# Attention phase: PSUM banks 3 to 5 reassigned to the q/k/v projections and the probability transposes, with matching waits and slot order

A Trainium2 kernel in raw Bass, reviewed for correctness before it was run.

## The reference

~~~python
import numpy as np
import jax
import jax.numpy as jnp
def _softmax(x, axis=-1):
    return jax.nn.softmax(x, axis=axis)
def _gelu(x):
    return jax.nn.gelu(x, approximate=True)
def _silu(x):
    return jax.nn.silu(x)
def _sigmoid(x):
    return jax.nn.sigmoid(x)
def _layernorm(x, axis=-1, eps=1e-05):
    m = jnp.mean(x, axis=axis, keepdims=True)
    v = jnp.var(x, axis=axis, keepdims=True)
    return (x - m) / jnp.sqrt(v + eps)
def _scatter_add(tgt, idx, src, axis=0):
    return tgt.at[idx].add(src)
def _segment_sum(src, seg, n):
    return jax.ops.segment_sum(src, seg, n)
kernel_name = 'mk_macaron_d1_jaxref_r8_cac156'
def setup_inputs(seed: int=0):
    np.random.seed(seed)
    _w = jnp.asarray
    def _L0_attn_setup():
        import jax, jax.numpy as jnp
        import numpy as np
        B, M, D, H, K, V = (4, 256, 128, 16, 64, 64)
        key = jax.random.key(seed)
        ks = jax.random.split(key, 5)
        return {'x': jax.random.normal(ks[0], (B, M, D), dtype=jnp.float32), 'P_q': jax.random.normal(ks[1], (H, D, K), dtype=jnp.float32) * 0.02, 'P_k': jax.random.normal(ks[2], (H, D, K), dtype=jnp.float32) * 0.02, 'P_v': jax.random.normal(ks[3], (H, D, V), dtype=jnp.float32) * 0.02, 'P_o': jax.random.normal(ks[4], (H, D, V), dtype=jnp.float32) * 0.02}
    _L0_attn_in = _L0_attn_setup()
    def _L0_ffn_setup():
        import jax, jax.numpy as jnp
        import numpy as np
        B, S, H = (2, 256, 128)
        E, F, K = (64, 64, 8)
        G, TG = (8, 4)
        SCALE = 2.5
        F_SH = 64
        def _gate(x, gate_w, gate_bias):
            scores = jax.nn.sigmoid(x @ gate_w.T)
            sc = scores + gate_bias[None, :]
            T = x.shape[0]
            group_scores = jax.lax.top_k(sc.reshape(T, G, E // G), 2)[0].sum(-1)
            _, gidx = jax.lax.top_k(group_scores, TG)
            gmask = jnp.zeros((T, G), sc.dtype).at[jnp.arange(T)[:, None], gidx].set(1.0)
            smask = jnp.repeat(gmask, E // G, axis=1)
            masked = jnp.where(smask > 0, sc, -jnp.inf)
            _, tidx = jax.lax.top_k(masked, K)
            tw = jnp.take_along_axis(scores, tidx, axis=1)
            tw = tw / (tw.sum(-1, keepdims=True) + 1e-20)
            return (tidx, tw * SCALE)
        key = jax.random.key(seed)
        ks = jax.random.split(key, 9)
        def w(k, shape, fan_in):
            return jax.random.normal(k, shape, jnp.float32) / np.float32(np.sqrt(fan_in))
        return {'hidden_states': jax.random.normal(ks[0], (B, S, H), jnp.float32), 'gate_w': w(ks[1], (E, H), H), 'gate_bias': jax.random.normal(ks[2], (E,), jnp.float32) * 0.01, 'We_gate': w(ks[3], (E, H, F), H), 'We_up': w(ks[4], (E, H, F), H), 'We_down': w(ks[5], (E, F, H), F), 'Ws_gate': w(ks[6], (H, F_SH), H), 'Ws_up': w(ks[7], (H, F_SH), H), 'Ws_down': w(ks[8], (F_SH, H), F_SH)}
    _L0_ffn_in = _L0_ffn_setup()
    _d = {'L0_attn_x': _L0_attn_in['x'], 'L0_attn_P_q': _L0_attn_in['P_q'], 'L0_attn_P_k': _L0_attn_in['P_k'], 'L0_attn_P_v': _L0_attn_in['P_v'], 'L0_attn_P_o': _L0_attn_in['P_o'], 'L0_ffn_gate_w': _L0_ffn_in['gate_w'], 'L0_ffn_gate_bias': _L0_ffn_in['gate_bias'], 'L0_ffn_We_gate': _L0_ffn_in['We_gate'], 'L0_ffn_We_up': _L0_ffn_in['We_up'], 'L0_ffn_We_down': _L0_ffn_in['We_down'], 'L0_ffn_Ws_gate': _L0_ffn_in['Ws_gate'], 'L0_ffn_Ws_up': _L0_ffn_in['Ws_up'], 'L0_ffn_Ws_down': _L0_ffn_in['Ws_down']}
    _x0 = _d['L0_attn_x']
    _d['L0_attn_x'] = jax.random.normal(jax.random.fold_in(jax.random.key(seed), 1), (16, 256, 128), dtype=_x0.dtype)
    del _x0
    return _d
def reference(L0_attn_x, L0_attn_P_q, L0_attn_P_k, L0_attn_P_v, L0_attn_P_o, L0_ffn_gate_w, L0_ffn_gate_bias, L0_ffn_We_gate, L0_ffn_We_up, L0_ffn_We_down, L0_ffn_Ws_gate, L0_ffn_Ws_up, L0_ffn_Ws_down):
    def _L0_attn_ref(x, P_q, P_k, P_v, P_o):
        import jax, jax.numpy as jnp
        import numpy as np
        B, M, D, H, K, V = (4, 256, 128, 16, 64, 64)
        Q = jnp.einsum('bmd,hdk->bhmk', x, P_q)
        Kt = jnp.einsum('bmd,hdk->bhmk', x, P_k)
        Vt = jnp.einsum('bmd,hdv->bhmv', x, P_v)
        scale = 1.0 / jnp.sqrt(jnp.asarray(K, dtype=x.dtype))
        logits = jnp.einsum('bhmk,bhnk->bhmn', Q, Kt) * scale
        m = logits.shape[-1]
        causal = jnp.tril(jnp.ones((m, m), dtype=bool))
        logits = jnp.where(causal[None, None], logits, jnp.asarray(-jnp.inf, dtype=logits.dtype))
        weights = jax.nn.softmax(logits, axis=-1)
        o = jnp.einsum('bhmn,bhnv->bhmv', weights, Vt)
        y = jnp.einsum('bhmv,hdv->bmd', o, P_o)
        return y
    def _L0_ffn_ref(hidden_states, gate_w, gate_bias, We_gate, We_up, We_down, Ws_gate, Ws_up, Ws_down):
        import jax, jax.numpy as jnp
        import numpy as np
        B, S, H = (2, 256, 128)
        E, F, K = (64, 64, 8)
        G, TG = (8, 4)
        SCALE = 2.5
        F_SH = 64
        def _gate(x, gate_w, gate_bias):
            scores = jax.nn.sigmoid(x @ gate_w.T)
            sc = scores + gate_bias[None, :]
            T = x.shape[0]
            group_scores = jax.lax.top_k(sc.reshape(T, G, E // G), 2)[0].sum(-1)
            _, gidx = jax.lax.top_k(group_scores, TG)
            gmask = jnp.zeros((T, G), sc.dtype).at[jnp.arange(T)[:, None], gidx].set(1.0)
            smask = jnp.repeat(gmask, E // G, axis=1)
            masked = jnp.where(smask > 0, sc, -jnp.inf)
            _, tidx = jax.lax.top_k(masked, K)
            tw = jnp.take_along_axis(scores, tidx, axis=1)
            tw = tw / (tw.sum(-1, keepdims=True) + 1e-20)
            return (tidx, tw * SCALE)
        b, s, h = hidden_states.shape
        x = hidden_states.reshape(-1, h).astype(jnp.float32)
        tidx, tw = _gate(x, gate_w, gate_bias)
        T = x.shape[0]
        w_dense = jnp.zeros((T, E), tw.dtype).at[jnp.arange(T)[:, None], tidx].add(tw)
        def body(acc, ws):
            wg, wu, wdn, cw = ws
            hmid = jax.nn.silu(x @ wg) * (x @ wu)
            return (acc + cw[:, None] * (hmid @ wdn), None)
        y, _ = jax.lax.scan(body, jnp.zeros_like(x), (We_gate, We_up, We_down, w_dense.T))
        y = y.reshape(b, s, h)
        shared = jax.nn.silu(hidden_states @ Ws_gate) * (hidden_states @ Ws_up) @ Ws_down
        return y + shared
    x = L0_attn_x
    x = x + 0.5 * _L0_ffn_ref(_layernorm(x, axis=-1), L0_ffn_gate_w, L0_ffn_gate_bias, L0_ffn_We_gate, L0_ffn_We_up, L0_ffn_We_down, L0_ffn_Ws_gate, L0_ffn_Ws_up, L0_ffn_Ws_down)
    x = x + _L0_attn_ref(_layernorm(x, axis=-1), L0_attn_P_q, L0_attn_P_k, L0_attn_P_v, L0_attn_P_o)
    x = x + 0.5 * _L0_ffn_ref(_layernorm(x, axis=-1), L0_ffn_gate_w, L0_ffn_gate_bias, L0_ffn_We_gate, L0_ffn_We_up, L0_ffn_We_down, L0_ffn_Ws_gate, L0_ffn_Ws_up, L0_ffn_Ws_down)
    return x
_drawn_inputs = setup_inputs
def setup_inputs(seed=0):
    import zlib
    import numpy as np
    out = dict(_drawn_inputs(seed))
    spreads = {}
    factors = {'L0_attn_P_q': 6.67, 'L0_attn_P_k': 8.0}
    for name, (base, spread) in spreads.items():
        noise = np.random.default_rng([zlib.crc32(name.encode()), seed]).standard_normal(out[name].shape)
        drawn = base * np.exp(spread * noise) if base else spread * noise
        out[name] = jnp.asarray(drawn.astype(out[name].dtype))
    for name, factor in factors.items():
        out[name] = (out[name] * factor).astype(out[name].dtype)
    return out
~~~

## The kernel before

This version passed the check below.

Parts that the change does not touch are left out, as marked.

~~~python
from contextlib import ExitStack
import concourse.bass as bass
from concourse import mybir
F32 = mybir.dt.float32
F32R = mybir.dt.float32r
BF16 = mybir.dt.bfloat16
ALU = mybir.AluOpType
ACT = mybir.ActivationFunctionType
AX_X = mybir.AxisListType.X
P = 128
D = 128
E = 64
F = 64
NG = 8
TOPK_GROUPS = 4
PAIRS = E // 2
SLOTS = PAIRS + 1
H = 16
HD = 64
SEQ = 256
CT = 4
CHUNK = CT * P
SCALE = 2.5
LN_EPS = 1e-5
OFF = -3.0e38
TAKEN = -3.3e38
MASKED = -1.0e30
LEAD_F = 6
GROUP = 8
SPREAD = 4
PIECES_AFTER = {1: (9, 10, 11), 3: (12, 13, 14), 5: (15, 16, 17)}
LANDINGS = 6
SPLITS = {3: (3,), 4: (4,), 5: (5,), 8: (6,), 10: (7,), 11: (8,), 12: (9,), 13: (10,), 14: (11,),
          28: (12, 13, 14), 30: (15,), 31: (16,), 32: (17,)}
LEAD_A = 3
def weight_pieces(w, dr):
    pieces = []
    n = GROUP * P
    def add(hi, lo, src):
        rows, cols = hi.shape
        pieces.append((w["landing"][0:rows, len(pieces) % LANDINGS, 0:cols], hi, lo, src))
# ... lines 42 to 56 left out
def ffn(nc, tag, w, x_all, psum, mix_rows, load=None, out=None):
    NC = x_all.shape[1] // CT
    gate_bank, up_bank = psum[0:3], psum[3:6]
    acc, misc = psum[6], psum[7]
    with ExitStack() as ctx:
        def sb(name, shape, dt=F32):
            return ctx.enter_context(nc.sbuf_tensor(tag + name, shape, dt))
        def sem(name):
            return ctx.enter_context(nc.semaphore(tag + name))
# ... lines 66 to 113 left out
        GROUPS = PAIRS // SPREAD
        LN_STEPS = 3
        ROUTE_STEPS = 25
        MOMENTS, APPLY, TURN_XN, LOGITS, TURN_LOGITS, ROUTE_FROM, TURN_MIX = 6, 7, 9, 11, 13, 14, 27
        TURN_PO = (20, 22)
# ... lines 119 to 141 left out
        def _(pe):
            def turn_gw():
                pe.wait_ge(ident_ready, 1)
                pe.wait_ge(gw_landed, 16)
                nc.tensor.transpose(acc[:, 0:E], gw_raw[:, :], w["ident"][0:E, 0:E]).then_inc(gw_turned, 1)
            def turn_po(i):
                if i == 0:
# ... lines 149 to 152 left out
                for j in range(4):
                    mm = nc.tensor.transpose(misc[:, j * P:(j + 1) * P], po_raw[:, (4 * i + j) * P:(4 * i + j + 1) * P],
                                             w["ident"][:, :])
                mm.then_inc(po_turned, 1)
            def turn_xn(n):
                pe.wait_ge(ln_step, LN_STEPS * n + 3)
                for j in range(CT):
                    mm = nc.tensor.transpose(misc[:, j * P:(j + 1) * P], xn[:, j, :], w["ident"][:, :])
                mm.then_inc(xn_turned, 1)
            def logits(n):
                pe.wait_ge(xT_lo_done, n + 1)
# ... lines 164 to 166 left out
                for a, (wk, xt) in enumerate((("gw_hi", xT_hi), ("gw_lo", xT_hi), ("gw_hi", xT_lo))):
                    mm = nc.tensor.matmul(misc[:, :], w[wk][:, :], xt[:, half(n, CHUNK)],
                                          start=(a == 0), stop=(a == 2))
                mm.then_inc(logits_done, 1)
            def turn_logits(n):
                pe.wait_ge(score_done, 2 * n + 1)
                for j in range(CT):
                    mm = nc.tensor.transpose(misc[:, j * P:(j + 1) * P], yT[:, j * P:(j + 1) * P], w["ident"][:, :])
                mm.then_inc(logits_done, 1)
            def turn_mix(n):
                pe.wait_ge(route_step, ROUTE_STEPS * (n + 1))
# ... lines 178 to 180 left out
                for j in range(CT // 2):
                    mm = nc.tensor.transpose(misc[:, j * P:(j + 1) * P], mix[:, j * P:(j + 1) * P],
                                             w["ident"][:, :])
                mm.then_inc(mix_turned, 1)
            def three(bank, kind, p, rhs_hi, rhs_lo, start=True, stop=True):
                hi, lo = w[kind + "_hi"][:, p * P:(p + 1) * P], w[kind + "_lo"][:, p * P:(p + 1) * P]
# ... lines 187 to 217 left out
            def turn_y(c, last):
                pe.wait_ge(yT_done, c + 1)
                pe.wait_ge(mixT_done, c + 1 if last else c + 2)
                for j in range(CT):
                    mm = nc.tensor.transpose(misc[:, j * P:(j + 1) * P], yT[:, j * P:(j + 1) * P], w["ident"][:, :])
                mm.then_inc(y_turned, 1)
            def slot(c, q, last):
                if q < SLOTS or not last:
# ... lines 226 to 251 left out
        def _(act):
            def weight_high(n):
                act.wait_ge(landed[n], 16)
                raw, hi, _, _ = pieces[n]
                nc.scalar.copy(hi, raw).then_inc(hi_split, 1)
            def copy_po(i):
                act.wait_ge(po_turned, i + 1)
                nc.scalar.copy(w["po_hi"][:, 4 * i * P:4 * (i + 1) * P], misc[:, :]).then_inc(po_copied, 1)
            def xT_high(n):
                act.wait_ge(xn_turned, n + 1)
                nc.scalar.copy(xT_hi[:, half(n, CHUNK)], misc[:, :]).then_inc(xT_hi_done, 1)
            def sigmoid(n):
                act.wait_ge(logits_done, 2 * n + 1)
                nc.scalar.activation(yT[:, :], misc[:, :], ACT.Sigmoid).then_inc(score_done, 1)
            def copy_score(n):
                act.wait_ge(logits_done, 2 * n + 2)
# ... lines 268 to 271 left out
            def copy_mixT(n):
                act.wait_ge(mix_turned, n + 1)
                if not (isinstance(n, int) and n == 0):
                    act.wait_ge(mix_stored, 32 * n)
                nc.scalar.copy(mixT[:, :], misc[:, 0:CHUNK // 2]).then_inc(mixT_done, 1)
            def silu(c, p):
                act.wait_ge(gate_done, SLOTS * c + p + 1)
# ... lines 279 to 281 left out
            def high(c, p):
# ... lines 283 to 286 left out
                if p >= 3 or not (isinstance(c, int) and c == 0):
                    act.wait_ge(down_done, SLOTS * c + p - 2)
                nc.scalar.copy(hid_hi[:, p % 3, :], hid[:, p % 3, :]).then_inc(hid_hi_done, 1)
            def copy_y(c):
                act.wait_ge(down_done, SLOTS * (c + 1))
                nc.scalar.mul(yT[:, :], acc[:, :], 0.5).then_inc(yT_done, 1)
            def slot(c, q, last):
                if q == SLOTS + 3:
# ... lines 295 to 312 left out
            if load:
                act.wait_ge(gw_turned, 1)
                nc.scalar.copy(w["gw_hi"][:, 0:E], acc[:, 0:E]).then_inc(gw_split, 1)
            xT_high(0)
            if load:
# ... lines 318 to 330 left out
        def _(dve):
# ... lines 332 to 337 left out
            def weight_low(n):
                dve.wait_ge(hi_split, n + 1)
                raw, hi, lo, _ = pieces[n]
                nc.vector.tensor_tensor(lo, raw, hi.bitcast(F32), ALU.subtract).then_inc(lo_split, 1)
            def po_low(i):
                dve.wait_ge(po_copied, i + 1)
# ... lines 344 to 366 left out
            def xT_low(n):
                dve.wait_ge(xT_hi_done, n + 1)
                nc.vector.tensor_tensor(xT_lo[:, half(n, CHUNK)], misc[:, :],
                                        xT_hi[:, half(n, CHUNK)].bitcast(F32), ALU.subtract).then_inc(xT_lo_done, 1)
            def route(n, i):
                tt, V = nc.vector.tensor_tensor, nc.vector
# ... lines 373 to 455 left out
            def gated_product(c, p):
                dve.wait_ge(silu_done, SLOTS * c + p + 1)
                dve.wait_ge(up_done, SLOTS * c + p + 1)
                nc.vector.tensor_tensor(hid[:, p % 3, :], up_bank[p % 3][:, :], hid[:, p % 3, :], ALU.mult).then_inc(gated, 1)
            def weighted_product(c, p):
                dve.wait_ge(gated, SLOTS * c + p + 1)
# ... lines 462 to 466 left out
            def update_x(c):
                dve.wait_ge(y_turned, c + 1)
                t = x_all[:, tiles(c), :].rearrange("p t d -> p (t d)")
                nc.vector.tensor_tensor(t, misc[:, :], t, ALU.add).then_inc(x_updated, 1)
            def slot(c, q, last):
                routing = not last and ROUTE_FROM <= q <= ROUTE_FROM + ROUTE_STEPS // 2
# ... lines 473 to 494 left out
            if load:
                for kind in ("wd_hi", "wd_lo"):
                    nc.vector.memset(w[kind][F:P, PAIRS * P:SLOTS * P].bitcast(F32), 0.0).then_inc(wd_padded, 1)
            ln_moments(0)
            ln_apply(0)
# ... lines 500 to 517 left out
        def _(pool):
            def first_constants():
                nc.gpsimd.memset(w["ident"][:, :], 0.0).then_inc(const_step, 1)
                pool.wait_ge(const_step, 1)
                nc.gpsimd.affine_select(out=w["ident"][:, :], in_=w["ident"][:, :], compare_op=ALU.not_equal,
# ... lines 523 to 546 left out
            def rstd_of(n):
                pool.wait_ge(ln_step, LN_STEPS * n + 2)
                nc.gpsimd.tensor_tensor(veps[:, :], moments[:, :, 1], w["eps"][:, 0:veps.shape[1]], ALU.add).then_inc(rstd_step, 1)
                pool.wait_ge(rstd_step, 2 * n + 1)
                if not (isinstance(n, int) and n == 0):
# ... lines 552 to 557 left out
            def slot(c, q, last):
                if q < SLOTS or not last:
                    low(*place(c, q))
                if not last and q == MOMENTS:
# ... lines 562 to 571 left out
        def _(sp):
# ... lines 573 to 579 left out
            def spread(n, g):
                if g == 0:
                    sp.wait_ge(mix_stored, 32 * (n + 1))
                if g >= 2 or not (isinstance(n, int) and n == 0):
                    sp.wait_ge(weighted, PAIRS * n + SPREAD * (g - 1))
                rows = mix_rows[n] if isinstance(n, int) else mix_rows[bass.ds(n, 1)].rearrange("a e t -> (a e) t")
# ... lines 586 to 589 left out
            def store_x(c):
                sp.wait_ge(x_updated, c + 1)
                sp.dma_start(out[:, tiles(c), :], x_all[:, tiles(c), :]).then_inc(stored, 16)
            def piece(n):
                raw, _, _, src = pieces[n]
                if n >= attn_piece:
                    sp.wait_ge(lo_split, shared_piece)
                elif n >= shared_piece:
                    sp.wait_ge(lo_split, LANDINGS + 1)
                elif n >= LANDINGS:
                    sp.wait_ge(lo_split, n - LANDINGS + 1)
                if len(src.shape) == 3:
# ... lines 602 to 621 left out
                    piece(n)
                sp.dma_start(x_all[:, CT:, :], x[:, CT:, :]).then_inc(x_rest, 16)
                for n in range(LANDINGS, LANDINGS + 3):
                    piece(n)
            chunk(0)
            with sp.Fori(1, NC) as n:
                chunk(n)
            if out is not None:
                store_x(NC - 1)
                sp.wait_ge(stored, 16 * NC)
            sp.wait_ge(mix_stored, 32 * NC)
def attention(nc, w, x_all, psum):
    TB = SEQ // P
    NB = x_all.shape[1] // TB
    QUADS = H // 4
    STEPS = 2 * QUADS
    NPB = P + SEQ
    scores_late, scores_early = psum[0:2], psum[2]
    ring = psum[3:6]
    q_bank = v_bank = ring[0]
    k_bank = ring[1]
    turn_bank = (ring[2], ring[1], ring[2])
    o_bank, acc = psum[6], psum[7]
    with ExitStack() as ctx:
        def sb(name, shape, dt=F32):
            return ctx.enter_context(nc.sbuf_tensor("a_" + name, shape, dt))
        def sem(name):
            return ctx.enter_context(nc.semaphore("a_" + name))
        xn = sb("xn", [P, TB, D])
        stats, moments = sb("stats", [P, TB, 6]), sb("moments", [P, TB, 2])
        veps, rstd = sb("veps", [P, TB]), sb("rstd", [P, TB])
        hold = sb("hold", [P, 1])
        xT_hi = sb("xT_hi", [P, 2, SEQ], F32R)
        xT_lo = sb("xT_lo", [P, 2, SEQ], F32R)
        qT = sb("qT", [P, 2, 2, SEQ])
        kZ = sb("kZ", [P, 2, 2, 2, SEQ])
        v = sb("v", [P, 2, TB, 4 * HD])
        prob = sb("prob", [P, 2, 4 * NPB])
        probT = sb("probT", [P, 4 * NPB])
        oT_hi = sb("oT_hi", [P, 2, 2, SEQ], F32R)
        oT_lo = sb("oT_lo", [P, 2, 2, SEQ], F32R)
        yT = sb("yT", [P, SEQ])
        top, bias = sb("top", [P, 2, 2, 2, 2]), sb("bias", [P, 2, 2, 2, 2])
        mass, inv = sb("mass", [P, 2, 2, 2, 2]), sb("inv", [P, 2, 2, 2, 2])
        zeroed = sem("zeroed")
        ln_step, rstd_step, xn_turned = sem("ln_step"), sem("rstd_step"), sem("xn_turned")
        xT_hi_done, xT_lo_done = sem("xT_hi_done"), sem("xT_lo_done")
        proj_done, q_read, k_read, v_read = sem("proj_done"), sem("q_read"), sem("k_read"), sem("v_read")
        scores_done, top_step, bias_done = sem("scores_done"), sem("top_step"), sem("bias_done")
        exp_done, inv_done, normed = sem("exp_done"), sem("inv_done"), sem("normed")
        prob_turned, probT_done = sem("prob_turned"), sem("probT_done")
        o_done, oT_hi_done, oT_done, out_done = sem("o_done"), sem("oT_hi_done"), sem("oT_done"), sem("out_done")
        yT_done, y_turned, x_updated = sem("yT_done"), sem("y_turned"), sem("x_updated")
        LN_STEPS = 3
        def at(c, k):
            return STEPS * c + k, 2 * c + k // QUADS
        def tiles(b):
            return slice(b * TB, (b + 1) * TB) if isinstance(b, int) else bass.ds(b * TB, TB)
        def run(engine, engine_slot):
            for k in range(LEAD_A):
                engine_slot(0, k, False)
            with engine.Fori(0, NB // 2 - 1) as c:
                for k in range(LEAD_A, STEPS + LEAD_A):
                    engine_slot(c, k, False)
            for k in range(LEAD_A, STEPS + LEAD_A):
                engine_slot(NB // 2 - 1, k, True)
        block = ctx.enter_context(nc.Block())
        @block.tensor
        def _(pe):
            def turn_xn(c, k):
                s, b = at(c, k)
                pe.wait_ge(ln_step, LN_STEPS * (b + 1) + 3)
                pe.wait_ge(v_read, s + 1)
                turn_xn_tiles()
            def turn_xn_tiles():
                for j in range(TB):
                    mm = nc.tensor.transpose(v_bank[:, j * P:(j + 1) * P], xn[:, j, :], w["ident"][:, :])
                mm.then_inc(xn_turned, 1)
            def project_qk(c, k, a, last):
                s, b = at(c, k)
                side, quad = k // QUADS % 2, k % QUADS
                xh, xl = xT_hi[:, side, :], xT_lo[:, side, :]
                if a == 0 and quad == 0:
                    pe.wait_ge(xT_lo_done, b + 1)
                if a == 0 and quad == 2 and k >= LEAD_A:
                    pe.wait_ge(x_updated, b)
                if a == 0 and quad == 3 and not (last and k == STEPS - 1):
                    pe.wait_ge(xT_lo_done, b + 2)
                if a == 0:
                    pe.wait_ge(v_read, s)
                elif not (isinstance(c, int) and c == 0 and k < 2):
                    pe.wait_ge(probT_done, 3 * s - 4)
                kind = ("pq", "pk")[a]
                for pair in range(2):
                    cols = slice((2 * quad + pair) * P, (2 * quad + pair + 1) * P)
                    o = (q_bank, k_bank)[a][:, pair * SEQ:(pair + 1) * SEQ]
                    hi, lo = w[kind + "_hi"][:, cols], w[kind + "_lo"][:, cols]
                    nc.tensor.matmul(o, hi, xh, start=True, stop=False)
                    nc.tensor.matmul(o, lo, xh, start=False, stop=False)
                    mm = nc.tensor.matmul(o, hi, xl, start=False, stop=True)
                mm.then_inc(proj_done, 1)
            def project_v(c, k):
                s, _ = at(c, k)
                side, quad = k // QUADS % 2, k % QUADS
                xh, xl = xT_hi[:, side, :], xT_lo[:, side, :]
                pe.wait_ge(q_read, s + 1)
                cols = slice(quad * 4 * HD, (quad + 1) * 4 * HD)
                hi, lo = w["pv_hi"][:, cols], w["pv_lo"][:, cols]
                for j in range(TB):
                    o = v_bank[:, j * SEQ:(j + 1) * SEQ]
                    t = slice(j * P, (j + 1) * P)
                    nc.tensor.matmul(o, xh[:, t], hi, start=True, stop=False)
                    nc.tensor.matmul(o, xh[:, t], lo, start=False, stop=False)
                    mm = nc.tensor.matmul(o, xl[:, t], hi, start=False, stop=True)
                mm.then_inc(proj_done, 1)
            def score_early(c, k):
                s, _ = at(c, k)
                i = k % 2
                pe.wait_ge(q_read, s + 1)
                pe.wait_ge(k_read, s + 1)
                pe.wait_ge(exp_done, 2 * s)
                for pair in range(2):
                    early = scores_early[:, pair * SEQ:(pair + 1) * SEQ]
                    nc.tensor.matmul(early, qT[:, i, pair, 0:P], kZ[:, i, pair, :, 0:P], start=True, stop=False)
                    mm = nc.tensor.matmul(early, w["ident_b"][:, :], w["mask"][:, :], start=False, stop=True)
                mm.then_inc(scores_done, 1)
            def score_late(c, k):
                i = k % 2
                for pair in range(2):
                    late = scores_late[pair]
                    nc.tensor.matmul(late[:, :], qT[:, i, pair, P:SEQ], kZ[:, i, pair, :, :], start=True, stop=False)
                    nc.tensor.matmul(late[:, :].rearrange("p (h n) -> p h n", h=2)[:, :, P:SEQ], w["ident_b"][:, :],
                                     w["mask"][:, :], start=False, stop=True).then_inc(scores_done, 1)
            def turn_prob(c, k, g, live):
                s, _ = at(c, k)
                pe.wait_ge(normed, 2 * s + (1 if g == 0 else 2))
                if g == 1 and live:
                    pe.wait_ge(k_read, s + 2)
                elif g == 2:
                    pe.wait_ge(probT_done, 3 * s + 1)
                elif not (isinstance(c, int) and c == 0 and k == 0):
                    pe.wait_ge(probT_done, 3 * s - g)
                bank = turn_bank[g]
                for j in range(4):
                    n = 4 * g + j
                    mm = nc.tensor.transpose(bank[:, j * P:(j + 1) * P], prob[:, k % 2, n * P:(n + 1) * P],
                                             w["ident"][:, :])
                mm.then_inc(prob_turned, 1)
            def weigh_values(c, k):
                s, _ = at(c, k)
                i = k % 2
                pe.wait_ge(v_read, s + 1)
                pe.wait_ge(oT_done, s)
                for pair in range(2):
                    pe.wait_ge(probT_done, 3 * s + 2 + pair)
                    for kb in range(2):
                        for h in range(2):
                            hh = 2 * pair + h
                            cols = slice(hh * NPB + kb * SEQ, hh * NPB + (SEQ if kb == 0 else NPB))
                            mm = nc.tensor.matmul(o_bank[h * HD:(h + 1) * HD, pair * SEQ + kb * P:(pair + 1) * SEQ],
                                                  v[:, i, kb, hh * HD:(hh + 1) * HD], probT[:, cols],
                                                  start=(kb == 0), stop=(kb == 1))
                mm.then_inc(o_done, 1)
            def output(c, k):
                s, b = at(c, k)
                quad = k % QUADS
                pe.wait_ge(oT_done, s + 1)
                if quad == 0:
                    pe.wait_ge(yT_done, b)
                for pair in range(2):
                    n = 2 * quad + pair
                    hi, lo = w["po_hi"][:, n * P:(n + 1) * P], w["po_lo"][:, n * P:(n + 1) * P]
                    oh, ol = oT_hi[:, k % 2, pair, :], oT_lo[:, k % 2, pair, :]
                    nc.tensor.matmul(acc[:, 0:SEQ], hi, oh, start=(n == 0), stop=False)
                    nc.tensor.matmul(acc[:, 0:SEQ], lo, oh, start=False, stop=False)
                    mm = nc.tensor.matmul(acc[:, 0:SEQ], hi, ol, start=False, stop=(n == 2 * QUADS - 1))
                mm.then_inc(out_done, 1)
            def turn_y(c, k, live):
                s, b = at(c, k)
                pe.wait_ge(yT_done, b)
                if live:
                    pe.wait_ge(v_read, s + 1)
                for j in range(TB):
                    mm = nc.tensor.transpose(v_bank[:, j * P:(j + 1) * P], yT[:, j * P:(j + 1) * P],
                                             w["ident"][:, :])
                mm.then_inc(y_turned, 1)
            def slot(c, k, last):
                live = k < STEPS or not last
                soft = k >= 1 and (k - 1 < STEPS or not last)
                if live:
                    project_qk(c, k, 0, last)
                    project_qk(c, k, 1, last)
                if live:
                    project_v(c, k)
                if k >= 2 and (k - 2 < STEPS or not last):
                    output(c, k - 2)
                if soft:
                    turn_prob(c, k - 1, 0, live)
                if live:
                    score_early(c, k)
                if soft:
                    turn_prob(c, k - 1, 1, live)
                    turn_prob(c, k - 1, 2, live)
                if k % QUADS == 1 and k >= LEAD_A:
                    turn_y(c, k, live)
                if k % QUADS == 2 and not last:
                    turn_xn(c, k)
                if live:
                    score_late(c, k)
                if soft:
                    weigh_values(c, k - 1)
            pe.wait_ge(ln_step, LN_STEPS)
            turn_xn_tiles()
            run(pe, slot)
        @block.scalar
        def _(act):
            def xT_high(n, side):
                act.wait_ge(xn_turned, n + 1)
                nc.scalar.copy(xT_hi[:, side, :], v_bank[:, 0:SEQ]).then_inc(xT_hi_done, 1)
            def exps(c, k, pair):
                s, _ = at(c, k)
                i = k % 2
                if pair == 0 and not (isinstance(c, int) and c == 0 and k < 2):
                    act.wait_ge(prob_turned, 3 * s - 3)
                act.wait_ge(bias_done, 2 * s + pair + 1)
                early = scores_early[:, pair * SEQ:(pair + 1) * SEQ]
                for h in range(2):
                    o = (2 * pair + h) * NPB
                    nc.scalar.activation(prob[:, i, o:o + P], early[:, h * P:(h + 1) * P], ACT.Exp,
                                         bias=bias[:, i, pair, 0, h:h + 1], scale=HD ** -0.5,
                                         accum_out=mass[:, i, pair, 0, h:h + 1])
                    e = nc.scalar.activation(prob[:, i, o + P:o + NPB],
                                             scores_late[pair][:, h * SEQ:(h + 1) * SEQ], ACT.Exp,
                                             bias=bias[:, i, pair, 1, h:h + 1], scale=HD ** -0.5,
                                             accum_out=mass[:, i, pair, 1, h:h + 1])
                e.then_inc(exp_done, 1)
            def oT_high(c, k):
# ... lines 859 to 861 left out
                act.wait_ge(o_done, s + 1)
                nc.scalar.copy(oT_hi[:, k % 2, :, :], o_bank[:, :].rearrange("p (a n) -> p a n", a=2))\
                    .then_inc(oT_hi_done, 1)
            def copy_k(c, k):
# ... lines 866 to 869 left out
                for h in range(2):
                    rows = slice(h * HD, (h + 1) * HD)
                    cp = nc.scalar.copy(kZ[rows, k % 2, :, h, :], k_bank[rows, :].rearrange("p (a n) -> p a n", a=2))
                cp.then_inc(k_read, 1)
            def copy_probT(c, k):
                s, _ = at(c, k)
                for g in range(3):
                    act.wait_ge(prob_turned, 3 * s + g + 1)
                    if g == 0:
                        act.wait_ge(o_done, s)
                    nc.scalar.copy(probT[:, g * 4 * P:(g + 1) * 4 * P],
                                   turn_bank[g][:, :]).then_inc(probT_done, 1)
            def copy_y(c, k):
                _, b = at(c, k)
                act.wait_ge(out_done, QUADS * b)
                nc.scalar.copy(yT[:, :], acc[:, 0:SEQ]).then_inc(yT_done, 1)
            def slot(c, k, last):
                soft = k >= 1 and (k - 1 < STEPS or not last)
                if soft:
                    exps(c, k - 1, 0)
                if k >= 2 and (k - 2 < STEPS or not last):
                    oT_high(c, k - 2)
                if soft:
                    exps(c, k - 1, 1)
                if k < STEPS or not last:
                    copy_k(c, k)
                if k % QUADS == 1 and k >= LEAD_A:
                    copy_y(c, k)
                if soft:
                    copy_probT(c, k - 1)
                if k % QUADS == 2 and not last:
                    xT_high(at(c, k)[1] + 1, (k // QUADS + 1) % 2)
            xT_high(0, 0)
            run(act, slot)
        @block.vector
        def _(dve):
            def ln_moments(n):
                if not (isinstance(n, int) and n == 0):
                    dve.wait_ge(rstd_step, 2 * n)
                for j in range(TB):
                    i = nc.vector.bn_stats(stats[:, j, :], x_all[:, tiles(n), :][:, j, :])
                i.then_inc(ln_step, 1)
                dve.wait_ge(ln_step, LN_STEPS * n + 1)
                nc.vector.memset(hold[:, :], 0.0)
                for j in range(TB):
                    i = nc.vector.bn_aggr(moments[:, j, :], stats[:, j, :])
                i.then_inc(ln_step, 1)
            def ln_apply(n):
                dve.wait_ge(rstd_step, 2 * n + 2)
                dve.wait_ge(xn_turned, n)
                for j in range(TB):
                    i = nc.vector.tensor_scalar(xn[:, j, :], x_all[:, tiles(n), :][:, j, :], moments[:, j, 0:1],
                                                rstd[:, j:j + 1], ALU.subtract, ALU.mult)
                i.then_inc(ln_step, 1)
            def xT_low(n, side):
                dve.wait_ge(xT_hi_done, n + 1)
                nc.vector.tensor_tensor(xT_lo[:, side, :], v_bank[:, 0:SEQ], xT_hi[:, side, :].bitcast(F32),
                                        ALU.subtract).then_inc(xT_lo_done, 1)
            def copy_q(c, k):
                s, _ = at(c, k)
                if not (isinstance(c, int) and c == 0 and k < 2):
                    dve.wait_ge(scores_done, 3 * s - 3)
                dve.wait_ge(proj_done, 3 * s + 1)
                nc.vector.tensor_copy(qT[:, k % 2, :, :], q_bank[:, :].rearrange("p (a n) -> p a n", a=2))\
                    .then_inc(q_read, 1)
            def copy_v(c, k):
                s, _ = at(c, k)
                if not (isinstance(c, int) and c == 0 and k < 2):
                    dve.wait_ge(o_done, s - 1)
                dve.wait_ge(proj_done, 3 * s + 3)
                nc.vector.tensor_copy(v[:, k % 2, :, :], v_bank[:, :].rearrange("p (a n) -> p a n", a=TB))\
                    .then_inc(v_read, 1)
            def normalise(c, k, pair):
                s, _ = at(c, k)
                i = k % 2
                dve.wait_ge(exp_done, 2 * s + pair + 1)
                nc.vector.reciprocal(inv[:, i, pair, :, :], mass[:, i, pair, :, :]).then_inc(inv_done, 1)
                dve.wait_ge(inv_done, 2 * s + pair + 1)
                for h in range(2):
                    o = (2 * pair + h) * NPB
                    for late, (a, b) in enumerate(((o, o + P), (o + P, o + NPB))):
                        m = nc.vector.tensor_scalar(prob[:, i, a:b], prob[:, i, a:b],
                                                    inv[:, i, pair, late, h:h + 1], None, ALU.mult)
                m.then_inc(normed, 1)
            def oT_low(c, k):
                s, _ = at(c, k)
                dve.wait_ge(oT_hi_done, s + 1)
                nc.vector.tensor_tensor(oT_lo[:, k % 2, :, :], o_bank[:, :].rearrange("p (a n) -> p a n", a=2),
                                        oT_hi[:, k % 2, :, :].bitcast(F32), ALU.subtract).then_inc(oT_done, 1)
            def maxima(c, k):
                s, _ = at(c, k)
                i = k % 2
                dve.wait_ge(scores_done, 3 * s + 1)
                early = scores_early[:, :].rearrange("p (a h n) -> p a h n", a=2, h=2)
                nc.vector.tensor_reduce(top[:, i, :, 0, :], early, AX_X, ALU.max)
                for pair in range(2):
                    dve.wait_ge(scores_done, 3 * s + pair + 2)
                    late = scores_late[pair][:, :].rearrange("p (h n) -> p h n", h=2)
                    nc.vector.tensor_reduce(top[:, i, pair, 1, :], late, AX_X, ALU.max).then_inc(top_step, 1)
                    dve.wait_ge(top_step, 2 * s + pair + 1)
                    nc.vector.tensor_scalar(bias[:, i, pair, :, :], top[:, i, pair, :, :], -HD ** -0.5, None,
                                            ALU.mult).then_inc(bias_done, 1)
            def update_x(c, k):
                _, b = at(c, k)
                dve.wait_ge(y_turned, b)
                t = x_all[:, tiles(b - 1), :].rearrange("p t d -> p (t d)")
                nc.vector.tensor_tensor(t, v_bank[:, 0:SEQ], t, ALU.add).then_inc(x_updated, 1)
            def slot(c, k, last):
                live = k < STEPS or not last
                soft = k >= 1 and (k - 1 < STEPS or not last)
                b = at(c, k)[1]
                if live:
                    copy_q(c, k)
                if k >= 2 and (k - 2 < STEPS or not last):
                    oT_low(c, k - 2)
                if soft:
                    normalise(c, k - 1, 0)
                    normalise(c, k - 1, 1)
                if k % QUADS == 1 and not last:
                    ln_moments(b + 1)
                if k % QUADS == 2 and not last:
                    ln_apply(b + 1)
                if live:
                    copy_v(c, k)
                if k % QUADS == 1 and k >= LEAD_A:
                    update_x(c, k)
                if k % QUADS == 2 and not last:
                    xT_low(b + 1, (k // QUADS + 1) % 2)
                if live:
                    maxima(c, k)
            for i in range(2):
                for h in range(2):
                    rows = slice((1 - h) * HD, (2 - h) * HD)
                    nc.vector.memset(kZ[rows, i, :, h, :], 0.0)
            ln_moments(0)
            ln_apply(0)
# ... lines 1006 to 1008 left out
        def _(pool):
            def rstd_of(n):
                pool.wait_ge(ln_step, LN_STEPS * n + 2)
                nc.gpsimd.tensor_tensor(veps[:, :], moments[:, :, 1], w["eps"][:, 0:veps.shape[1]], ALU.add).then_inc(rstd_step, 1)
                pool.wait_ge(rstd_step, 2 * n + 1)
                nc.gpsimd.tensor_tensor(rstd[:, :], veps[:, :], w["minus_half"][:, 0:TB], ALU.pow)\
# ... lines 1015 to 1018 left out
def macaron(nc, x, P_q, P_k, P_v, P_o, gate_w, gate_bias, We_gate, We_up, We_down, Ws_gate, Ws_up, Ws_down, out):
    B, M, _ = x.shape
# ... lines 1021 to 1026 left out
    mix_rows = nc.dram_tensor("mix_rows", (tiles // CT, E, CHUNK), F32, kind="Internal").ap()
    with ExitStack() as ctx:
        def sb(name, shape, dt=F32):
            return ctx.enter_context(nc.sbuf_tensor(name, shape, dt))
# ... lines 1031 to 1035 left out
        with nc.sbuf_tensor("landing", [P, LANDINGS, H * HD], F32) as landing:
# ... lines 1037 to 1042 left out
        w["bias"] = sb("gate_bias", [P, E])
        w["ident"] = sb("ident", [P, P])
        w["ident_b"] = sb("ident_b", [P, P], BF16)
        w["mask"] = sb("mask", [P, 2 * P], BF16)
# ... lines 1047 to 1049 left out
        psum = [ctx.enter_context(nc.psum_tensor(f"bank{i}", [P, 512], F32)) for i in range(8)]
        ffn(nc, "f1_", w, x_all, psum, mix_rows, load=(x_v, dr))
        attention(nc, w, x_all, psum)
        ffn(nc, "f2_", w, x_all, psum, mix_rows, out=out_v)
_INS = ["L0_attn_x", "L0_attn_P_q", "L0_attn_P_k", "L0_attn_P_v", "L0_attn_P_o", "L0_ffn_gate_w", "L0_ffn_gate_bias",
        "L0_ffn_We_gate", "L0_ffn_We_up", "L0_ffn_We_down", "L0_ffn_Ws_gate", "L0_ffn_Ws_up", "L0_ffn_Ws_down"]
def kernel(**inputs):
# ... lines 1057 to 1062 left out
    for name in _INS:
        a = _np.ascontiguousarray(inputs[name])
        arrays[f"in_{name}"] = a
        args.append(nc.dram_tensor(f"in_{name}", a.shape, _mybir.dt.from_np(a.dtype), kind="ExternalInput").ap())
    x = arrays["in_L0_attn_x"]
    out = nc.dram_tensor("out_0", x.shape, _mybir.dt.from_np(x.dtype), kind="ExternalOutput").ap()
# ... lines 1069 to 1072 left out
~~~

## The change

The change gives each of the q, k and v projections its own PSUM bank and lets the three groups of probability transposes use the same three banks, one group per bank. A projection waits for the probability copy that last used its bank, and a transpose group waits for the q, k or v read that frees it, so the three chains run independently. The small transposes of `xn` and `yT` share the q bank through `spare_bank`. On PE the first transpose group moves ahead of `output`, and on DVE the first `normalise` moves ahead of `copy_q`, so that this group can start early.

~~~diff
--- before.py
+++ after.py
@@ -636,12 +636,10 @@
     QUADS = H // 4
     STEPS = 2 * QUADS
     NPB = P + SEQ
     scores_late, scores_early = psum[0:2], psum[2]
-    ring = psum[3:6]
-    q_bank = v_bank = ring[0]
-    k_bank = ring[1]
-    turn_bank = (ring[2], ring[1], ring[2])
+    q_bank, k_bank, v_bank = turn_bank = psum[3:6]
+    spare_bank = q_bank
     o_bank, acc = psum[6], psum[7]
     with ExitStack() as ctx:
         def sb(name, shape, dt=F32):
             return ctx.enter_context(nc.sbuf_tensor("a_" + name, shape, dt))
@@ -690,13 +688,13 @@
         def _(pe):
             def turn_xn(c, k):
                 s, b = at(c, k)
                 pe.wait_ge(ln_step, LN_STEPS * (b + 1) + 3)
-                pe.wait_ge(v_read, s + 1)
+                pe.wait_ge(probT_done, 3 * s - 2)
                 turn_xn_tiles()
             def turn_xn_tiles():
                 for j in range(TB):
-                    mm = nc.tensor.transpose(v_bank[:, j * P:(j + 1) * P], xn[:, j, :], w["ident"][:, :])
+                    mm = nc.tensor.transpose(spare_bank[:, j * P:(j + 1) * P], xn[:, j, :], w["ident"][:, :])
                 mm.then_inc(xn_turned, 1)
             def project_qk(c, k, a, last):
                 s, b = at(c, k)
                 side, quad = k // QUADS % 2, k % QUADS
@@ -706,12 +704,12 @@
                 if a == 0 and quad == 2 and k >= LEAD_A:
                     pe.wait_ge(x_updated, b)
                 if a == 0 and quad == 3 and not (last and k == STEPS - 1):
                     pe.wait_ge(xT_lo_done, b + 2)
-                if a == 0:
-                    pe.wait_ge(v_read, s)
-                elif not (isinstance(c, int) and c == 0 and k < 2):
-                    pe.wait_ge(probT_done, 3 * s - 4)
+                if not (isinstance(c, int) and c == 0 and k < 2):
+                    pe.wait_ge(probT_done, 3 * s - 5 + a)
+                elif k == 1:
+                    pe.wait_ge((q_read, k_read)[a], 1)
                 kind = ("pq", "pk")[a]
                 for pair in range(2):
                     cols = slice((2 * quad + pair) * P, (2 * quad + pair + 1) * P)
                     o = (q_bank, k_bank)[a][:, pair * SEQ:(pair + 1) * SEQ]
@@ -723,9 +721,12 @@
             def project_v(c, k):
                 s, _ = at(c, k)
                 side, quad = k // QUADS % 2, k % QUADS
                 xh, xl = xT_hi[:, side, :], xT_lo[:, side, :]
-                pe.wait_ge(q_read, s + 1)
+                if not (isinstance(c, int) and c == 0 and k < 2):
+                    pe.wait_ge(probT_done, 3 * s - 3)
+                elif k == 1:
+                    pe.wait_ge(v_read, 1)
                 cols = slice(quad * 4 * HD, (quad + 1) * 4 * HD)
                 hi, lo = w["pv_hi"][:, cols], w["pv_lo"][:, cols]
                 for j in range(TB):
                     o = v_bank[:, j * SEQ:(j + 1) * SEQ]
@@ -754,14 +755,12 @@
                                      w["mask"][:, :], start=False, stop=True).then_inc(scores_done, 1)
             def turn_prob(c, k, g, live):
                 s, _ = at(c, k)
                 pe.wait_ge(normed, 2 * s + (1 if g == 0 else 2))
-                if g == 1 and live:
-                    pe.wait_ge(k_read, s + 2)
-                elif g == 2:
-                    pe.wait_ge(probT_done, 3 * s + 1)
-                elif not (isinstance(c, int) and c == 0 and k == 0):
-                    pe.wait_ge(probT_done, 3 * s - g)
+                if live:
+                    pe.wait_ge((q_read, k_read, v_read)[g], s + 2)
+                elif g == 2 or not (isinstance(c, int) and c == 0 and k == 0):
+                    pe.wait_ge(probT_done, 3 * s - 2 + g)
                 bank = turn_bank[g]
                 for j in range(4):
                     n = 4 * g + j
                     mm = nc.tensor.transpose(bank[:, j * P:(j + 1) * P], prob[:, k % 2, n * P:(n + 1) * P],
@@ -799,11 +798,11 @@
             def turn_y(c, k, live):
                 s, b = at(c, k)
                 pe.wait_ge(yT_done, b)
                 if live:
-                    pe.wait_ge(v_read, s + 1)
+                    pe.wait_ge(probT_done, 3 * s - 2)
                 for j in range(TB):
-                    mm = nc.tensor.transpose(v_bank[:, j * P:(j + 1) * P], yT[:, j * P:(j + 1) * P],
+                    mm = nc.tensor.transpose(spare_bank[:, j * P:(j + 1) * P], yT[:, j * P:(j + 1) * P],
                                              w["ident"][:, :])
                 mm.then_inc(y_turned, 1)
             def slot(c, k, last):
                 live = k < STEPS or not last
@@ -812,12 +811,12 @@
                     project_qk(c, k, 0, last)
                     project_qk(c, k, 1, last)
                 if live:
                     project_v(c, k)
+                if soft:
+                    turn_prob(c, k - 1, 0, live)
                 if k >= 2 and (k - 2 < STEPS or not last):
                     output(c, k - 2)
-                if soft:
-                    turn_prob(c, k - 1, 0, live)
                 if live:
                     score_early(c, k)
                 if soft:
                     turn_prob(c, k - 1, 1, live)
@@ -836,9 +835,9 @@
         @block.scalar
         def _(act):
             def xT_high(n, side):
                 act.wait_ge(xn_turned, n + 1)
-                nc.scalar.copy(xT_hi[:, side, :], v_bank[:, 0:SEQ]).then_inc(xT_hi_done, 1)
+                nc.scalar.copy(xT_hi[:, side, :], spare_bank[:, 0:SEQ]).then_inc(xT_hi_done, 1)
             def exps(c, k, pair):
                 s, _ = at(c, k)
                 i = k % 2
                 if pair == 0 and not (isinstance(c, int) and c == 0 and k < 2):
@@ -922,9 +921,9 @@
                                                 rstd[:, j:j + 1], ALU.subtract, ALU.mult)
                 i.then_inc(ln_step, 1)
             def xT_low(n, side):
                 dve.wait_ge(xT_hi_done, n + 1)
-                nc.vector.tensor_tensor(xT_lo[:, side, :], v_bank[:, 0:SEQ], xT_hi[:, side, :].bitcast(F32),
+                nc.vector.tensor_tensor(xT_lo[:, side, :], spare_bank[:, 0:SEQ], xT_hi[:, side, :].bitcast(F32),
                                         ALU.subtract).then_inc(xT_lo_done, 1)
             def copy_q(c, k):
                 s, _ = at(c, k)
                 if not (isinstance(c, int) and c == 0 and k < 2):
@@ -972,19 +971,20 @@
             def update_x(c, k):
                 _, b = at(c, k)
                 dve.wait_ge(y_turned, b)
                 t = x_all[:, tiles(b - 1), :].rearrange("p t d -> p (t d)")
-                nc.vector.tensor_tensor(t, v_bank[:, 0:SEQ], t, ALU.add).then_inc(x_updated, 1)
+                nc.vector.tensor_tensor(t, spare_bank[:, 0:SEQ], t, ALU.add).then_inc(x_updated, 1)
             def slot(c, k, last):
                 live = k < STEPS or not last
                 soft = k >= 1 and (k - 1 < STEPS or not last)
                 b = at(c, k)[1]
+                if soft:
+                    normalise(c, k - 1, 0)
                 if live:
                     copy_q(c, k)
                 if k >= 2 and (k - 2 < STEPS or not last):
                     oT_low(c, k - 2)
                 if soft:
-                    normalise(c, k - 1, 0)
                     normalise(c, k - 1, 1)
                 if k % QUADS == 1 and not last:
                     ln_moments(b + 1)
                 if k % QUADS == 2 and not last:
~~~

## The check

The check is the build for the chip, then a run in the instruction-level simulator with its race detector on. The run must end, and the outputs must be finite and agree with the reference within bounds. The ways it can end:

A. it passes
B. a data race: two accesses to the same memory (SBUF, PSUM or DRAM) that nothing orders, a PSUM bank conflict among them
C. a semaphore race: a wait that different increments can meet, or an increment or clear that is not ordered with a wait and can change what the wait sees
D. deadlock or hang: instructions wait on each other for ever, whether the build finds the cycle, the simulator stops, or the run times out
E. NaN or inf turns up in an output or on the way
F. wrong values: finite, but they differ from the reference by more than the check allows
G. a read of memory that was never written or still holds another tile's data, or an access out of bounds
H. the build refuses the kernel: no space, an operand or instruction that the hardware rules do not allow, or a check of the builder such as low-precision accumulation
I. the chip stops the program with an error

## The review, before the run

Notation: slot s is one call of `slot`. It projects step s, turns the probabilities of step s-1 and outputs step s-2. There are 16 sequences of 4 steps, so s runs from 0 to 63, plus two drain slots with work.

**Bank 3 (q, group 0, spare), least trusted.** Five kinds of access share it.
- The q projection of s waits `probT_done >= 3*s - 5`, which is 3(s-2)+1, the copy of group 0 of step s-2.
- `copy_q` follows through `proj_done >= 3s+1`.
- Group 0 of step s-1 waits on `(q_read, k_read, v_read)[g], s + 2` with its own s one lower, so `q_read >= s+1`. That is this slot's copy.
- `turn_y` and `turn_xn` wait `probT_done >= 3*s - 2`, which is 3(s-1)+1, the group 0 copy of this same slot.
- The following q projection must also wait for the spare readers, and two kept lines do that.
  - After `turn_y` (k=5, 9) the next slot has quad 2 and waits `x_updated, b`. At c=0, k=6 this is 1, and at k=10 it is 2; both match the `update_x` counts.
  - After `turn_xn` (k=2, 6, 10) the next slot has quad 3 and waits `xT_lo_done, b + 2`. At c=0, k=3 it needs 2: one from the prologue and one from k=2. At c=7, k=3 it needs 16, and `xT_low(15)` gives the 16th.
  - `xT_low` waits for `xT_hi_done`, so the ACT read is covered too.

**Bank 4 and bank 5.** The k projection waits 3s-4 = 3(s-2)+2. The v projection waits 3s-3 = 3(s-2)+3. Groups 1 and 2 wait `k_read` and `v_read >= s+1`. `weigh_values(s-1)` already makes PE observe `probT_done >= 3s` at the end of slot s, so these projection waits are mostly redundant.

**First slots.** Slot 0 needs no bank wait beyond `xT_lo_done >= 1` on bank 3. Slot 1 waits `q_read`, `k_read` and `v_read >= 1`, and no probability transpose has run yet. Slot 2 waits `probT_done` 1, 2, 3, produced by slot 1's groups. `turn_xn` in slot 2 needs 4, which is group 0 of step 1.

**Drain.** At c=7, k=8 `live` is false. The groups of step 63 wait `3*s - 2 + g` = 187, 188, 189, the copies of step 62. PE waited for the projection reads of step 63 in slot 63. At k=9 `turn_y` has no `probT_done` wait, but `weigh_values` at k=8 already waited up to 192, so bank 3 is free.

**Deadlock.**
- DVE now begins a slot with `normalise(s-1, 0)`. It needs `exps(s-1, 0)`, which needs `bias_done` from DVE slot s-1 and `prob_turned >= 3s-6` from PE slot s-2. Neither depends on `copy_q(s)`.
- PE group 0 needs only that `normalise` and `copy_q(s)`, and `copy_q(s)` needs the q projection and, from step 2 on, `scores_done >= 3*s-3`, which comes earlier on PE.
- `output(s-2)` then needs `oT_low(s-2)`, fed by `weigh_values(s-2)` in PE slot s-1.
- `turn_y` waits for `copy_y`, which needs `out_done >= 4b`. `output` still precedes it, and ACT runs `copy_y` before `copy_probT`, so there is no cycle.
- `turn_xn` needs `ln_apply`, which DVE runs before `copy_v`, so that closes as well.

**SBUF buffers.**
- Group 0 reads `prob` columns 0:512. Pair 0 owns 0:768, so `normed >= 2s+1` is enough.
- `v`, `probT`, `mass` and `inv` keep their old guards, and none leaned on the removed `v_read` or `q_read` waits.
- `qT` and `kZ` are still guarded for reading by `score_early`.

**PSUM rules.** The Trainium skill's PSUM page says different engines must not touch one bank and quadrant together, reads included. Every change of engine on banks 3 to 5 passes through PE or, for the `xT` pair, `xT_hi_done`. Each projection region opens with `start=True`, and the earlier group in its bank is already complete. All columns read are written first.

**Semaphores and Python.** Each semaphore in the changed waits has a single incrementing engine. The chained assignment of `turn_bank` unpacks three banks, and no visible use of `ring` remains. Numerics are unchanged. The remaining doubt is the omitted lines in `oT_high` and `copy_k`, which the change does not touch.

Chances: A 91, B 3, C 1, D 2, E 0.5, F 1, G 0.5, H 1, I 0.

Forecast: A

## The result

The version passed the check.

## An earlier try

An earlier version of this change failed with a data race:

~~~text
PsumBankConflict: PSUM bank conflict (core 0): PE WRITE(bank5) and the earlier DVE READ(bank5) both use PSUM bank 5, partitions 0-31, and nothing orders them: the earlier instruction is DVE instruction #981 and engine PE is only synchronized with DVE instructions through #980. Two engines may not access one 2048-byte PSUM bank within the same 32-partition quadrant at the same time, reads included and whether or not their bytes overlap (here partitions 0-127 on DVE and 0-127 on PE): the bank is one single-ported RAM per partition and the hardware does not arbitrate. On trn2 the NEFF runs to completion and NRT reports TRAINIUM_NC_ERROR_TYPE_PSUM_COLLISION (NRT_EXEC_COMPLETED_WITH_ERR, code 1004), a colliding read can return corrupted data and a colliding Activation or DVE write is mostly dropped; measured for every pairing of a PE write, an Activation read or write and a DVE read or write in one block, clean across quadrants and across banks. Order the two with a semaphore wait, or put them on different banks. (neuron-cc's scheduler fences such pairs, in a pass concourse does not run; Tile serializes the accesses to each PSUM bank.)
[cut]
~~~

From that version to this one:

~~~diff
--- before.py
+++ after.py
@@ -701,33 +701,37 @@
                 xh, xl = xT_hi[:, side, :], xT_lo[:, side, :]
                 if a == 0 and quad == 0:
                     pe.wait_ge(xT_lo_done, b + 1)
                 if a == 0 and quad == 2 and k >= LEAD_A:
                     pe.wait_ge(x_updated, b)
                 if a == 0 and quad == 3 and not (last and k == STEPS - 1):
                     pe.wait_ge(xT_lo_done, b + 2)
                 if not (isinstance(c, int) and c == 0 and k < 2):
                     pe.wait_ge(probT_done, 3 * s - 5 + a)
+                elif k == 1:
+                    pe.wait_ge((q_read, k_read)[a], 1)
                 kind = ("pq", "pk")[a]
                 for pair in range(2):
                     cols = slice((2 * quad + pair) * P, (2 * quad + pair + 1) * P)
                     o = (q_bank, k_bank)[a][:, pair * SEQ:(pair + 1) * SEQ]
                     hi, lo = w[kind + "_hi"][:, cols], w[kind + "_lo"][:, cols]
                     nc.tensor.matmul(o, hi, xh, start=True, stop=False)
                     nc.tensor.matmul(o, lo, xh, start=False, stop=False)
                     mm = nc.tensor.matmul(o, hi, xl, start=False, stop=True)
                 mm.then_inc(proj_done, 1)
             def project_v(c, k):
                 s, _ = at(c, k)
                 side, quad = k // QUADS % 2, k % QUADS
                 xh, xl = xT_hi[:, side, :], xT_lo[:, side, :]
                 if not (isinstance(c, int) and c == 0 and k < 2):
                     pe.wait_ge(probT_done, 3 * s - 3)
+                elif k == 1:
+                    pe.wait_ge(v_read, 1)
                 cols = slice(quad * 4 * HD, (quad + 1) * 4 * HD)
                 hi, lo = w["pv_hi"][:, cols], w["pv_lo"][:, cols]
                 for j in range(TB):
                     o = v_bank[:, j * SEQ:(j + 1) * SEQ]
                     t = slice(j * P, (j + 1) * P)
                     nc.tensor.matmul(o, xh[:, t], hi, start=True, stop=False)
                     nc.tensor.matmul(o, xh[:, t], lo, start=False, stop=False)
                     mm = nc.tensor.matmul(o, xl[:, t], hi, start=False, stop=True)
                 mm.then_inc(proj_done, 1)
~~~

## Which parts matter

Each of these was run through the same check:

- the change without its part at lines 698 to 713 (from `mm = nc.tensor.transpose(v_bank[:, j * P:(j + 1) * P], xn[:, j, :], w[`) of the kernel before: failed with a data race ("PsumBankConflict: PSUM bank conflict (core 0): Activation READ(bank5) and the earlier PE WRITE(bank5) both use PSUM bank 5, partitions 0-31, and nothing orders them: the earlier instruction is PE instruction #2637 and engine Activation is only synchronized with PE instructions through #2635. Two engines may not access one 2048-byte PSUM bank within the same 32-partition quadrant at the same time, reads included and whether or not their bytes overlap (here partitions 0-127 on PE and 0-127 on Activation): the bank is one single-ported RAM per partition and")
- the change without its part at lines 727 to 763 (from `pe.wait_ge(q_read, s + 1)`) of the kernel before: failed with a data race ("PsumBankConflict: PSUM bank conflict (core 0): PE WRITE(bank5) and the earlier DVE READ(bank5) both use PSUM bank 5, partitions 0-31, and nothing orders them: the earlier instruction is DVE instruction #1003 and engine PE is only synchronized with DVE instructions through #997. Two engines may not access one 2048-byte PSUM bank within the same 32-partition quadrant at the same time, reads included and whether or not their bytes overlap (here partitions 0-127 on DVE and 0-127 on PE): the bank is one single-ported RAM per partition and the hardware does no")

## Why

**What changed hands.** Banks 3, 4 and 5 now each carry one projection (q, k, v) and one group of probability transposes. Bank 3 also takes the small `xn` and `yT` transposes. Both uses are PE writes, so the danger is a PE write meeting an ACT or DVE read of the previous content.

**Group transposes after projections.** `pe.wait_ge((q_read, k_read, v_read)[g], s + 2)` holds group g until the live projection in its bank has been read.
- The run without lines 727 to 763 decides this for group 2. There, group 2 waits only `normed` and `probT_done`.
- Count the DVE instructions in the unrolled first slots, leaving waits out and taking #981 as `copy_v` of slot 0. `maxima` is #982 to #986.
- In slot 1, `normalise` of pair 0 is #987 to #991, `copy_q` is #992, and `normalise` of pair 1 is #993 to #997. `ln_moments` is #998 to #1002 and `copy_v` is #1003.
- The message names #1003 and a synchronisation through #997. PE had waited for the second `normalise`, and nothing ordered it after `copy_v`, whose bank group 2 overwrites.

**Projections in slot 1.** No `probT_done` value exists yet, so `pe.wait_ge(v_read, 1)` does the work.
- The earlier try lacked it and failed with DVE #981 unordered and PE synchronised through #980. In slot 0 `copy_q` directly precedes `copy_v`, which matches: `score_early` of slot 0 had waited `q_read` 1, and nothing had waited `v_read` 1.
- The added waits on `(q_read, k_read)[a], 1` repeat what that `score_early` already ensured. By the code, only the `v_read` wait is indispensable; it was not tried alone (not run).

**Projections from slot 2 on.** `weigh_values` of slot s-1 makes PE observe `probT_done >= 3*(s-1)`. The new waits ask for 3s-5, 3s-4 and 3s-3, so all three are already met. They state the rule but are covered.

**Spare transposes.** They share bank 3 with group 0. `turn_xn`, and `turn_y` while live, wait `probT_done, 3 * s - 2`, the group 0 copy of the same slot. The next q projection is held by `pe.wait_ge(x_updated, b)` or `pe.wait_ge(xT_lo_done, b + 2)`, both unchanged.
- The run without lines 698 to 713 sends the `xn` transposes to `v_bank` while the readers stay on `spare_bank`.
- It failed with an ACT read of bank 5, synchronised with PE through #2635, against PE #2637. That fits `copy_probT` of group 2, ordered after the group's last transpose, with the two `xn` transposes following directly on PE. No PE count from the start supports this, so it is a reading of the message.
- The spare transposes belong on bank 3 because their wait covers only group 0.

**Drain.** `turn_y` at k=9 of the last trip has no `probT_done` wait. `weigh_values` at k=8 waited up to 3*63+3 = 192, so bank 3 is free.

**Not settled.**
- The first part left out also restored the old `project_qk` waits, so that run does not test them alone.
- The `q_read` wait of group 0 looks necessary by the code, since `project_v` no longer waits for `q_read` and `normalise` of pair 0 now precedes `copy_q`. It was not removed alone (not run).
- The moves in slot order on PE and DVE were not undone (not run), and no timing is shown.

## On a chip

The pass does not show how closely a chip's results track the simulator's: the Trainium skill's ScalarE page (Activation LUTs) measures `exp` up to 165 ULP off, and nothing shown says whether the simulator models that. It also leaves open whether the new order of banks is any faster, on which nothing is shown.

## The review in hindsight

The forecast was right. The step that decided it was checking every bank at start, steady state and drain with real counts. "Slot 1 waits `q_read`, `k_read` and `v_read >= 1`, and no probability transpose has run yet" covers exactly the hole of the earlier try. "Groups 1 and 2 wait `k_read` and `v_read >= s+1`" covers exactly the hole of the second run with a part left out.

The weighting was less good. Bank 3 was named as least trusted, yet every failing run reported bank 5, and the slot 1 start got one short passage. That passage also did not say that `score_early` in slot 0 already waits `q_read` and `k_read` to 1, which leaves `v_read` as the only new order there. "Mostly redundant" could have been firmer: from slot 2 on, all three projection waits are met by the preceding `weigh_values`.

## What to carry to other kernels

When PSUM banks are reassigned among uses, list for each bank the last reader of the old content on each engine and the wait that covers it, and do so separately for the first slots, the steady state and the drain. For a steady-state wait that is skipped at the start, check whether an earlier wait already gives the order or a substitute is needed: here a missing `v_read` wait in one early slot was a data race. When a helper write moves to another bank, move its readers and the wait that frees that bank with it. The Trainium skill's PSUM page applies the rule per bank and quadrant, so unordered accesses by two engines to one bank and quadrant can collide even where the bytes do not overlap.
